# A change to a kernel

A Trainium2 kernel in raw Bass. Each change is traced through the code before it is run; then its result is given, and at the end why.

## The inputs

From the reference program:

~~~python
kernel_name = 'mk_lm_tower_d1_tok_ids768_r4_bb73b2'
~~~

The reference program's inputs, by name, type and shape:

~~~text
x: int32 [64, 128]
L0_tok_emb: float32 [50257, 192]
L0_attn_W_qkv: float32 [192, 4608]
L0_attn_b_qkv: float32 [4608]
L0_attn_W_proj: float32 [1536, 192]
L0_attn_b_proj: float32 [192]
L0_ffn_switch_w: float32 [192, 8]
L0_ffn_switch_b: float32 [8]
L0_ffn_w1: float32 [8, 192, 768]
L0_ffn_b1: float32 [8, 768]
L0_ffn_w2: float32 [8, 768, 192]
L0_ffn_b2: float32 [8, 192]
~~~

## The kernel

This version passes the check below. Parts that the changes do not touch are left out, as marked.

~~~python
from contextlib import ExitStack
import concourse.bass as bass
from concourse import mybir
ALU = mybir.AluOpType
ACT = mybir.ActivationFunctionType
AX = mybir.AxisListType
F32 = mybir.dt.float32
F16 = mybir.dt.float16
BF16 = mybir.dt.bfloat16
I32 = mybir.dt.int32
U16 = mybir.dt.uint16
U8 = mybir.dt.uint8
P = 128
B, T = 64, 128
N = B * T
D = 192
HEADS = 8
HD = HEADS * D
DH = D // 2
GT = T // HEADS
G = N // GT
TG = G // P
CG = P // GT
UNIT = 2
CU = P // UNIT
CHUNKS = (G + 1 + CG - 1) // CG
E = 8
F = 768
FC = F // P
# ... lines 30 to 32 left out
MU = MS * CG
FILLS = 8
# ... lines 35 to 41 stand in the diff
BYTES = BIG + 2
PAY = BYTES + 2 * T
def build(nc, x, emb, w_qkv, b_qkv, w_proj, b_proj, sw, sb_, w1, b1, w2, b2, out):
    ctx = ExitStack()
    with ctx:
        def sb(name, shape, dt=F32):
            return ctx.enter_context(nc.sbuf_tensor(name, shape, dt))
# ... lines 49 to 56 stand in the diff
        AREA = 2 * 3 * HD
        area = sb("area", [P, AREA])
        wqkv_s = area[0:DH + 1, :].rearrange("p (h n) -> p h n", h=2)
# ... lines 60 to 62 left out
        w1_s = sb("w1_s", [DH + 1, 2, E, F])
        w2_s = sb("w2_s", [P, FC, E, D])
        b2_s = sb("b2_s", [E, D])
        WORK = 8192
        work = sb("work", [P, WORK])
        ident = sb("ident", [P, P])
        ident_h = sb("ident_h", [P, P], F16)
# ... lines 70 to 75 stand in the diff
        iota_rb = sb("iota_rb", [P, P], F16)
        iota_1h = sb("iota_1h", [P, P], F16)
        iota_f = sb("iota_f", [P, P])
# ... lines 79 to 127 left out
        mult = sb("mult", [P, 1])
        cur = sb("cur", [P, NCOL])
        cols = sb("cols", [P, CHUNKS + 1, NCOL])
        zl = sb("zl", [P, 1])
        zl_row = sb("zl_row", [GT, P])
        emb_t = sb("emb_t", [P, D])
# ... lines 134 to 147 stand in the diff
        zero0 = sb("zero0", [P, D + 2])
        bz = zero0[:, 0:D]
# ... lines 150 to 153 left out
        banks = [ctx.enter_context(nc.psum_tensor(f"bank{i}", [P, 512], F32)) for i in range(8)]
        mm = banks[0:4]
        ps_s = banks[4:6]
        ps_t = banks[6]
        ps_m = banks[7]
        ps_y = ps_m[:, 0:D]
        ps_x = ps_m[:, D:D + P]
# ... lines 161 to 166 stand in the diff
        ps_from = ps_s[1][:, 0:FROM]
        ps_zl = ps_m[:, 0:1]
        ps_zrow = ps_m[0:GT, 8:8 + P]
# ... lines 170 to 174 left out
        used = [0]
        def cut(base, n):
            a = used[0]
            used[0] += n
            assert used[0] <= base.shape[1]
            return base[:, a:a + n]
# ... lines 181 to 184 left out
        used[0] = 0
# ... lines 186 to 190 left out
        vp = cut(work, CG * D).rearrange("p (g v) -> p g v", g=CG)
        ex = cut(work, CG * P).rearrange("p (g l) -> p g l", g=CG)
        pt = at_k[:, 0:CG * P].rearrange("p (g l) -> p g l", g=CG)
# ... lines 194 to 202 stand in the diff
        tied = cut(area, P // 2).bitcast(F16)
# ... lines 204 to 210 stand in the diff
        kept = cut(area, GT)
        z_out = cut(area, GT)
        v_h = cut(area, 1).bitcast(F16)[:, 0:1]
        sc = cut(area, 24)
        si = cut(area, 4).bitcast(I32)
        acc3 = cut(area, 3)
        add3 = cut(area, 3)
        slot_i = cut(area, 1).bitcast(I32)
# ... lines 219 to 224 stand in the diff
        s_small_in = sem("s_small_in")
        s_w1_in = sem("s_w1_in")
        s_w2_in = sem("s_w2_in")
# ... lines 228 to 269 left out
        s_bx = sem("s_bx")
        s_bx_out = sem("s_bx_out")
        s_z0_mm = sem("s_z0_mm")
        s_bz = sem("s_bz")
        s_fill_out = sem("s_fill_out")
        s_cur = sem("s_cur")
# ... lines 276 to 282 stand in the diff
        s_acc3_mm = sem("s_acc3_mm")
# ... lines 284 to 290 stand in the diff
        s_cz_mm = sem("s_cz_mm")
        s_yo_mm = sem("s_yo_mm")
# ... lines 293 to 299 left out
        s_pool_steps = sem("s_pool_steps")
        block = ctx.enter_context(nc.Block())
# ... lines 302 to 311 stand in the diff
            sp.dma_start(x_i[B:2 * B, :], x).then_inc(s_x_in, 16)
            sp.dma_start(wqkv_s[0:DH, 0, :], w_qkv[0:DH, :]).then_inc(s_wqkv_in, 16)
            sp.dma_start(wqkv_s[0:DH, 1, :], w_qkv[DH:D, :]).then_inc(s_wqkv_in, 16)
# ... lines 315 to 321 stand in the diff
            sp.wait_ge(s_counts, 1)
            n = sp.value_load(counts_i[0:1, 0:1], min_val=1, max_val=CHUNKS)
# ... lines 324 to 345 stand in the diff
        @block.gpsimd
        def _(pool):
            def iota(out_, pattern, base, mult_):
                return pool.iota(out_, pattern, base=base, channel_multiplier=mult_, allow_small_or_imprecise_dtypes=True)
            iota(row_i[:, 0:1], [[0, 1]], 0, 1)
            pool.memset(c128[:, :], 128.0)
            pool.drain().then_inc(s_rows_set, 1)
            iota(ibase[0:B, :], [[1, B]], 1, 0)
            iota(ibase[B:2 * B, :], [[1, B]], 1 + B, 0)
            pool.drain()
# ... lines 356 to 358 left out
            pool.drain()
            pool.memset(reset_g[:, :, 0:1], 0.0)
            pool.affine_select(out=ident_h[:, :], in_=ident_h[:, :], compare_op=ALU.not_equal, fill=1.0, base=0,
                               pattern=[[-1, P]], channel_multiplier=1)
            pool.drain()
            for h in range(2):
                pool.affine_select(out=before_h[B * h:B * (h + 1), :].rearrange("p (h b) -> p h b", h=2),
                                   in_=ones_h[B * h:B * (h + 1), :].rearrange("p (h b) -> p h b", h=2),
                                   compare_op=ALU.is_gt, fill=0.0, base=-h, pattern=[[1, 2], [2, B]], channel_multiplier=-2)
                iota(gid_h[B * h:B * (h + 1), :], [[1, TG]], 1 + TG * h, 2 * TG)
            pool.drain()
            pool.drain().then_inc(s_order, 1)
# ... lines 371 to 373 left out
            iota(iota_ru[:, :], [[1, CU], [0, UNIT]], 1, 0)
            iota(iota_rb[:, :], [[CG, CG], [0, GT]], 1, 0)
# ... lines 376 to 381 stand in the diff
            pool.memset(zero0[:, :], 0.0)
            pool.memset(cz[:, :], 0.0)
            pool.drain()
            pool.memset(halfm[0:CU, :], -2.0)
            pool.memset(halfm[CU:P, :], -1.0)
            pool.drain()
# ... lines 388 to 392 left out
            pool.drain()
            pool.memset(xt[DH:DH + 1, 0, :], 1.0)
            pool.memset(xft[DH:DH + 1, 0, :], 1.0)
            pool.drain()
# ... lines 397 to 399 left out
            pool.affine_select(out=ident[:, :], in_=ident[:, :], compare_op=ALU.not_equal, fill=1.0, base=0,
                               pattern=[[-1, P]], channel_multiplier=1)
            pool.affine_select(out=lead_h[:, :].rearrange("p (h u) -> p h u", h=2), in_=lead_h[:, :].rearrange("p (h u) -> p h u", h=2),
                               compare_op=ALU.not_equal, fill=1.0, base=0, pattern=[[0, 2], [-UNIT, CU]], channel_multiplier=1)
            pool.drain().then_inc(s_consts, 1)
# ... lines 405 to 416 left out
            pool.drain()
            pool.tensor_tensor(slot_of[:, 3:4], slot_of[:, 0:1], slot_of[:, 2:3], ALU.add)
            pool.drain()
            pool.tensor_scalar(units[:, :, :], unit_of[:, :, :], slot_of[:, 3:4], None, ALU.is_equal)
            pool.tensor_scalar(others[:, :, :], others[:, :, :], slot_of[:, 1:2], -1e30, ALU.is_equal, ALU.mult)
            pool.drain()
            pool.tensor_scalar(unit_of[:, :, :], units[:, :, :], -1.0, 1.0, ALU.mult, ALU.add)
            pool.drain()
            pool.tensor_tensor(others[:, :, :], others[:, :, :],
                               unit_of[:, :, :].rearrange("p (o j) k -> p o (j k)", o=1).to_broadcast([MU, MS, P]), ALU.mult)
            pool.drain().then_inc(s_mask, 1)
            def deviation(s, count):
                pool.wait_ge(s_var, count)
                pool.sem_inc(s_pool_steps, 1)
                pool.tensor_scalar(s[:, 9:10], s[:, 7:8], EPS, None, ALU.add)
                pool.drain()
# ... lines 433 to 435 left out
            with pool.Fori(0, n) as c:
                pool.wait_ge(s_id, c + 1)
                pool.sem_inc(s_pool_steps, 1)
# ... lines 439 to 445 stand in the diff
                pool.sem_inc(s_pool_steps, 1)
                pool.wait_ge(s_fill_out, 16 * FILLS)
                pool.indirect_dma_start(out_halves, bass.IndirectOffsetOnAxis(ap=slot_i[:, 0:1], axis=0), yo, None,
# ... lines 449 to 457 left out
            pool.sem_inc(s_pool_steps, 1)
# ... lines 459 to 461 left out
        def _(se):
            se.dma_start(bproj_s[:, :], b_proj.rearrange("(o n) -> o n", o=1)).then_inc(s_small_in, 16)
            se.dma_start(wsw_s[0:DH, :, :], sw.rearrange("(h p) e -> p h e", h=2)).then_inc(s_small_in, 16)
            se.dma_start(wsw_s[DH:DH + 1, 0, :], sb_.rearrange("(o n) -> o n", o=1)).then_inc(s_small_in, 16)
            se.dma_start(wproj_s[:, :, :], w_proj.rearrange("(j p) d -> p j d", p=DH)).then_inc(s_wproj_in, 16)
            se.dma_start(w1_s[0:DH, 0, :, :], w1[:, 0:DH, :].rearrange("e p f -> p e f")).then_inc(s_w1_in, 16)
            x_bytes = x_i.bitcast(U8).rearrange("p (t k) -> p t k", k=4)
            se.wait_ge(s_x_in, 32)
            for t in range(TG):
                se.activation(pay[:, t, BYTES:BYTES + T], x_bytes[:, :, 1], ACT.Copy, scale=256.0)
                last = se.copy(pay[:, t, BYTES + T:PAY], x_bytes[:, :, 0])
# ... lines 473 to 475 left out
            with se.Fori(0, n) as c:
# ... lines 477 to 482 left out
                se.wait_ge(s_act_tiles, c * 9 + 12)
                se.dma_start(v_d, vn).then_inc(s_v_stored, 16)
                for i in range(4):
                    k = 3 + 2 * i
                    se.wait_ge(s_tile_mm, c * 15 + k + 1)
                    se.copy(qt[:, i % 2, :, 4 * (i // 2):4 * (i // 2) + 4, :].rearrange("p g j r -> p j g r"),
                            mm[k % 4][0:DH, :].rearrange("p (j g r) -> p j g r", j=4, g=CG)).then_inc(s_act_tiles, 1)
                se.wait_ge(s_v_stored, c * 16 + 16)
# ... lines 491 to 493 left out
                for half in range(2):
                    se.wait_ge(s_max, c * 2 + half + 1)
                    for g in range(4 * half, 4 * half + 4):
                        last = se.activation(ex[:, g, :], ps_s[half][:, P * (g % 4):P * (g % 4 + 1)], ACT.Exp, bias=sm[:, 1, g:g + 1])
                    last.then_inc(s_exp, 1)
                for half in range(2):
                    se.wait_ge(s_pt_mm, c * 2 + half + 1)
                    se.copy(pt[:, 4 * half:4 * half + 4, :].rearrange("p g a -> p (g a)"), ps_t[:, :]).then_inc(s_pt, 1)
                for i in range(2):
                    k = 11 + 2 * i
                    se.wait_ge(s_tile_mm, c * 15 + k + 1)
                    se.copy(ot[:, 0, :, 64 * i:64 * i + 64].rearrange("p j (g r) -> p g j r", r=GT),
# ... lines 506 to 516 stand in the diff
                    se.copy(yo[:, 4 * i * D:(4 * i + 2) * D], mm[2 * i][:, 0:2 * D]).then_inc(s_yo_act, 1)
            se.wait_ge(s_az, n)
            se.copy(zt[:, 10:GT, :], az[:, :].rearrange("p (r d) -> p r d", r=1).to_broadcast([P, GT - 10, D])).then_inc(s_zt_act, 1)
            se.nop()
        @block.tensor
        def _(pe):
# ... lines 523 to 531 left out
            for t in range(TG):
                last = pe.matmul(ps_s[0][:, 0:3], ones_h[:, :], cls[:, :, t], start=t == 0, stop=t == TG - 1)
            last.then_inc(s_rank_mm, 1)
# ... lines 535 to 537 left out
            def run_idle(k):
                for i in range(k):
                    pe.matmul(mm[3][:, :], ones_h[:, :], pay[:, :, :].rearrange("p t k -> p (t k)")[:, 0:512], start=True, stop=True)
# ... lines 541 to 544 left out
            def bank_left(c, k):
                prev = LEFT[k]
                base = 0 if k < 4 else 1
# ... lines 548 to 555 left out
            with pe.Fori(0, n) as c:
                pe.wait_ge(s_pick, c + 1)
                for t in range(TG):
                    pe.matmul(ps_from, pick[:, t, :], pay[:, t, 0:FROM], start=t == 0, stop=t == TG - 1)
                    last = pe.matmul(ps_row, pick[:, t, :], pay[:, t, FROM:PAY], start=t == 0, stop=t == TG - 1)
# ... lines 561 to 579 left out
                for i in range(8):
# ... lines 581 to 583 left out
                    for j in range(4):
                        a = which * HD + (4 * jb + j) * D + half * DH
                        o_ = mm[k % 4][0:DH, P * j:P * (j + 1)]
                        pe.matmul(o_, wqkv_s[:, 0, a:a + DH], xt[:, 0, :], start=True, stop=False)
                        last = pe.matmul(o_, wqkv_s[0:DH, 1, a:a + DH], xt[0:DH, 1, :], start=False, stop=True)
# ... lines 589 to 594 left out
                for half in range(2):
                    pe.matmul(ps_s[half][:, :], sides[:, half, :], others[:, :, :].rearrange("p s n -> p (s n)"), start=True, stop=False,
                              skip_group_check=True)
                    for g in range(4 * half, 4 * half + 4):
                        o_ = ps_s[half][:, P * (g % 4):P * (g % 4 + 1)]
                        for h in range(2):
                            last = pe.matmul(o_, qt[:, h, g, :, :].rearrange("p j r -> p (j r)"),
# ... lines 602 to 604 left out
                for half in range(2):
                    pe.wait_ge(s_p, c * 2 + half + 1)
                    pe.wait_ge(s_pt, c * 2 + half + 1)
                    for g in range(4 * half, 4 * half + 4):
                        last = pe.transpose(ps_t[:, P * (g % 4):P * (g % 4 + 1)], ex[:, g, :], ident[:, :])
                    last.then_inc(s_pt_mm, 1)
                pe.wait_ge(s_v_moved, c * 128 + 256)
                for i in range(4):
# ... lines 613 to 616 left out
                    for g in range(4 * gq, 4 * gq + 4):
                        last = pe.matmul(mm[k % 4][0:DH, P * (g % 4):P * (g % 4 + 1)],
                                         vp[:, g, half * DH:(half + 1) * DH], pt[:, g, :], start=True, stop=True)
                    last.then_inc(s_tile_mm, 1)
# ... lines 621 to 625 left out
                for j in range(HEADS):
                    for half in range(2):
                        last = pe.matmul(ps_y, ot[:, half, j, :], wproj_s[:, 2 * j + half, :],
                                         start=False, stop=j == HEADS - 1 and half == 1)
                last.then_inc(s_y_mm, 1)
                run_idle(11)
                pe.wait_ge(s_xf, c + 1)
                turn_rows(xf, ps_x, ps_x2).then_inc(s_xft_mm, 1)
# ... lines 634 to 660 stand in the diff
                    r = 2 * i + a
                    last = pe.matmul(mm[i][:, D * a:D * (a + 1)], lhs[:, 2 * r:2 * r + 2, :].rearrange("p h u -> p (h u)"), rhs,
# ... lines 663 to 700 stand in the diff
                for i in range(4):
                    rows_out(i, sel_k, acc, True).then_inc(s_yo_mm, 1)
            pe.nop()
        @block.vector
        def _(dve):
            def then(ins):
                dve.drain()
# ... lines 708 to 794 left out
            with dve.Fori(0, n) as c:
# ... lines 796 to 837 left out
                for i in range(4):
                    k = 4 + 2 * i
                    dve.wait_ge(s_tile_mm, c * 15 + k + 1)
                    dve.tensor_copy(kt[:, i % 2, :, 4 * (i // 2):4 * (i // 2) + 4, :].rearrange("p g j r -> p j g r"),
                                    mm[k % 4][0:DH, :].rearrange("p (j g r) -> p j g r", j=4, g=CG)).then_inc(s_dve_tiles, 1)
                dve.wait_ge(s_mrow_mm, c + 1)
                dve.tensor_copy(mrow[:, :], ps_t[:, 0:P]).then_inc(s_mrow, 1)
# ... lines 845 to 859 left out
                for i in range(2):
                    k = 12 + 2 * i
                    dve.wait_ge(s_tile_mm, c * 15 + k + 1)
                    dve.tensor_copy(ot[:, 1, :, 64 * i:64 * i + 64].rearrange("p j (g r) -> p g j r", r=GT),
                                    mm[k % 4][0:DH, :].rearrange("p (g j r) -> p g j r", g=4, j=HEADS)).then_inc(s_dve_tiles, 1)
                dve.wait_ge(s_y_mm, c + 1)
                then(dve.tensor_tensor(h1[:, :], h_cur[:, :], ps_y, ALU.add))
                dve.wait_ge(s_bx_out, c * 32 + 32)
                norm(xf, h1[:, :], st2, c * 2 + 2).then_inc(s_xf, 1)
                dve.wait_ge(s_xft_mm, c + 1)
                turned(xft).then_inc(s_xft, 1)
                dve.wait_ge(s_l_mm, c + 1)
                then(dve.tensor_reduce(rt[:, 0:1], ps_l, AX.X, ALU.max))
                dve.tensor_scalar(rt[:, 1:2], rt[:, 0:1], -1.0, None, ALU.mult)
                dve.tensor_scalar(rt[:, 24:32], ps_l, rt[:, 0:1], float(E), ALU.is_lt, ALU.mult).then_inc(s_lmax, 1)
# ... lines 875 to 885 stand in the diff
                dve.sem_inc(s_bz, 1)
            dve.memset(acc3, 0.0)
# ... lines 888 to 909 stand in the diff
                with dve.Fori(0, n) as c:
                    then(dve.tensor_copy(src, cols[:, bass.ds(c + 1, 1), 0:8].rearrange("p o k -> p (o k)")))
                    then(dve.tensor_scalar(tmp_a, gb, src[:, 2:3], None, ALU.is_gt))
                    then(dve.scalar_tensor_tensor(out=tmp_a, in0=pb, scalar=src[:, 0:1], in1=tmp_a, op0=ALU.is_equal, op1=ALU.mult))
                    then(dve.scalar_tensor_tensor(out=tmp_a, in0=pb, scalar=src[:, 0:1], in1=tmp_a, op0=ALU.is_lt, op1=ALU.add))
# ... lines 915 to 918 left out
                dve.scalar_tensor_tensor(out=tied, in0=rb, scalar=route, in1=tmp_a, op0=ALU.is_equal, op1=ALU.mult).then_inc(s_ahead, 1)
# ... lines 920 to 924 left out
                dve.tensor_scalar(sc[:, 4:5], p0, prob, many, ALU.is_lt, ALU.mult)
                dve.tensor_tensor(tie_p, tie_p, same, ALU.mult)
                then(dve.scalar_tensor_tensor(out=more, in0=more, scalar=float(GT), in1=over_p, op0=ALU.mult, op1=ALU.add))
# ... lines 928 to 938 stand in the diff
                then(dve.tensor_scalar(room, room, -1.0, float(CAP), ALU.mult, ALU.add))
                then(dve.scalar_tensor_tensor(out=paired(kept), in0=halves(ps_t[:, 0:GT]), scalar=room, in1=halves(zrow), op0=ALU.is_lt, op1=ALU.mult))
# ... lines 941 to 943 left out
                lead_ps = ps_t[:, GT + 1:GT + 2]
                dve.wait_ge(s_moved, (n + j) * 16)
# ... lines 946 to 959 stand in the diff
                dve.tensor_scalar(left, tot3[:, 0:1], -1.0, float(CAP), ALU.mult, ALU.add)
                then(dve.tensor_tensor(both, tot3[:, 1:2], mz[:, :], ALU.add))
                then(dve.tensor_scalar(left, left, 0.0, both, ALU.max, ALU.min))
                then(dve.tensor_tensor(si[:, 0:1], left, tot3[:, 2:3], ALU.subtract))
# ... lines 964 to 970 stand in the diff
                                              accum_out=sc[0:GT, 18:19]))
                dve.tensor_scalar(sc[:, 15:16], sc[:, 13:14], -NOWHERE, NOWHERE, ALU.mult, ALU.add)
                dve.tensor_scalar(sc[0:GT, 16:17], pcol[0:GT, :], part[0:GT, :], None, ALU.is_lt)
                then(dve.tensor_scalar(sc[0:GT, 19:20], sc[0:GT, 18:19], float(GT), pcol[0:GT, :], ALU.mult, ALU.add))
                dve.scalar_tensor_tensor(out=zslot_i, in0=sc[:, 13:14], scalar=sc[:, 14:15], in1=sc[:, 15:16], op0=ALU.mult, op1=ALU.add)
# ... lines 976 to 985 stand in the diff
                dve.drain().then_inc(s_az, 1)
                for i in range(2):
                    dve.wait_ge(s_yo_mm, j * 4 + 2 * i + 2)
                    dve.tensor_copy(yo[:, (4 * i + 2) * D:(4 * i + 4) * D], mm[2 * i + 1][:, 0:2 * D]).then_inc(s_yo_dve, 1)
                then(dve.tensor_copy(cur[:, :], cols[:, bass.ds(j + 1, 1), :].rearrange("p o k -> p (o k)")))
                dve.sem_inc(s_cur, 1)
            dve.tensor_copy(zt[:, 0:10, :], az[:, :].rearrange("p (r d) -> p r d", r=1).to_broadcast([P, 10, D])).then_inc(s_zt_dve, 1)
# ... lines 993 to 1009 left out
~~~

## The check

Each version is built for the chip and then run in the instruction-level simulator with its race detector on. The run must end, and the outputs must be finite and agree with the reference within bounds. A version can fail by a data race, a semaphore race, a deadlock, NaN or inf, wrong values, a read of memory that it has not written, or a refusal by the build. The simulator fills memory that was never written with NaN and refuses most reads of bytes that still belong to an earlier tile.

## Change 1, to the kernel above

~~~diff
--- before.py
+++ after.py
@@ -35,7 +35,10 @@
 EPS = 1e-5
 NOWHERE = 65536.0
 PAD = 65535
-NCOL = 24
+NCOL = 28
+TILE = 32
+SLOTS = 12 * TILE
+SPARE = 3
 GID, RANKZ, KIND = GT, GT + 1, GT + 2
 FROM = GT + 4
 BIG = FROM + GT
@@ -49,8 +52,7 @@
         def sem(name):
             return ctx.enter_context(nc.semaphore(name))
         v_d = nc.dram_tensor("v_d", (P, HD), F32, kind="Internal").ap()
-        bx_d = nc.dram_tensor("bx_d", (CHUNKS * P, 2 * D), F32, kind="Internal").ap()
-        xft_d = nc.dram_tensor("xft_d", (CHUNKS * DH, 2 * P), F32, kind="Internal").ap()
+        bx_d = nc.dram_tensor("bx_d", (CHUNKS * P, 2 * D + 1), F32, kind="Internal").ap()
         out_rows = out.rearrange("b t d -> (b t) d")
         out_halves = out.rearrange("b (g r) d -> (b g) (r d)", r=HALF)
         out_groups = out.rearrange("b (g r) d -> (b g) (r d)", r=GT)
@@ -70,6 +72,9 @@
         ones = sb("ones", [P, P])
         ones_h = sb("ones_h", [P, P], F16)
         before_h = sb("before_h", [P, P], F16)
+        lower_h = sb("lower_h", [P, P], F16)
+        iota_s = sb("iota_s", [P, SLOTS], F16)
+        pcol3 = sb("pcol3", [P, 3])
         first = sb("first", [P, P])
         lead_h = sb("lead_h", [P, P], F16)
         iota_ru = sb("iota_ru", [P, P], F16)
@@ -134,14 +139,20 @@
         h_cur = sb("h_cur", [P, D])
         h1 = sb("h1", [P, D])
         xn = sb("xn", [P, D])
-        bx = sb("bx", [P, 2 * D + 2])
+        bx = sb("bx", [P, 2 * D + 3])
         xf = bx[:, 0:D]
-        bm = bx[:, D:2 * D]
+        bm = bx[:, D + 1:2 * D + 1]
+        bx_p = bx[:, 2 * D + 1:2 * D + 2]
+        bx_r = bx[:, 2 * D + 2:2 * D + 3]
         xt = sb("xt", [DH + 1, 2, P])
         xft = sb("xft", [DH + 1, 2, P])
         st = sb("st", [P, 12])
         st2 = sb("st2", [P, 12])
         rt = sb("rt", [P, 40])
+        onehot = sb("onehot", [P, E], F16)
+        spill = sb("spill", [P, 4, E])
+        place_s = sb("place_s", [P, 6])
+        extra_i = sb("extra_i", [1, SPARE], I32)
         sm = sb("sm", [P, 4, CG])
         mrow = sb("mrow", [P, P])
         mdiag = sb("mdiag", [P, P])
@@ -161,6 +172,10 @@
         ps_x2 = ps_m[:, D + P:D + 2 * P]
         ps_l = ps_m[:, D + 2 * P:D + 2 * P + E]
         ps_z0 = ps_m[:, 0:D + 2]
+        ps_cum = ps_m[:, D + 16:D + 16 + E]
+        ps_cnt = ps_m[:, D + 16 + E:D + 16 + 2 * E]
+        ps_o = ps_m[:, 0:D]
+        ps_acc = ps_s[0][:, 0:D]
         ps_rank = ps_m[:, 0:3 * TG]
         ps_tot = ps_m[:, 32:35]
         ps_row = ps_t[:, 0:PAY - FROM]
@@ -194,9 +209,14 @@
         ot = at_q[0:DH, :].rearrange("p (h j t) -> p h j t", h=2, j=HEADS)
         used[0] = 0
         hg = cut(area, 2 * F).rearrange("p (a f) -> p a f", a=2)
+        ht = cut(area, F).rearrange("p (f s) -> p f s", f=FC)
+        xs = cut(area, 2 * SLOTS)[0:DH + 1, :].rearrange("p (h s) -> p h s", h=2)
+        perm = cut(area, SLOTS)
+        back = cut(area, 3 * P).rearrange("p (g t) -> p g t", g=3)
+        o_sb = cut(area, 3 * D).rearrange("p (g d) -> p g d", g=3)
+        xp = cut(area, D)
         acc = cut(area, D)
         yo = cut(area, HALF * D)
-        zt = cut(area, GT * D).rearrange("p (r d) -> p r d", r=GT)
         sel_b = cut(area, GT * CU).rearrange("p (s u) -> p s u", s=GT)
         sel_k = cut(area, GT * CU).rearrange("p (s u) -> p s u", s=GT)
         ahead = cut(area, P // 2).bitcast(F16)
@@ -204,7 +224,6 @@
         tmp_a = cut(area, P)
         tmp_b = cut(area, P)
         src = cut(area, 8)
-        w8 = cut(area, E)
         turned_e = cut(area, P)[0:E, :]
         zexc = cut(area, GT // 2).bitcast(F16)
         zinc = cut(area, GT)
@@ -219,6 +238,10 @@
         zslot_i = cut(area, 1).bitcast(I32)
         bslot_i = cut(area, 1).bitcast(I32)
         zsel = cut(area, P)[0:GT, :]
+        used[0] = 0
+        w1_x = cut(work, SPARE * 2 * F)[0:DH + 1, :].rearrange("p (t h f) -> p t h f", t=SPARE, h=2)
+        w2_x = cut(work, SPARE * FC * D).rearrange("p (t f d) -> p t f d", t=SPARE, f=FC)
+        zt = work[:, 0:GT * D].rearrange("p (r d) -> p r d", r=GT)
         s_x_in = sem("s_x_in")
         s_wqkv_in = sem("s_wqkv_in")
         s_wproj_in = sem("s_wproj_in")
@@ -276,7 +299,22 @@
         s_cur_in = sem("s_cur_in")
         s_turn_mm = sem("s_turn_mm")
         s_onehot = sem("s_onehot")
-        s_b2_mm = sem("s_b2_mm")
+        s_route = sem("s_route")
+        s_cnt_mm = sem("s_cnt_mm")
+        s_perm = sem("s_perm")
+        s_extra = sem("s_extra")
+        s_xs_mm = sem("s_xs_mm")
+        s_xs_act = sem("s_xs_act")
+        s_xs_dve = sem("s_xs_dve")
+        s_back = sem("s_back")
+        s_w1_x = sem("s_w1_x")
+        s_w2_x = sem("s_w2_x")
+        s_ht_mm = sem("s_ht_mm")
+        s_ht_act = sem("s_ht_act")
+        s_ht_dve = sem("s_ht_dve")
+        s_o_act = sem("s_o_act")
+        s_o_dve = sem("s_o_dve")
+        s_acc_mm = sem("s_acc_mm")
         s_ahead = sem("s_ahead")
         s_ahead_mm = sem("s_ahead_mm")
         s_acc3 = sem("s_acc3")
@@ -284,7 +322,6 @@
         s_h_mm = sem("s_h_mm")
         s_hg = sem("s_hg")
         s_o_mm = sem("s_o_mm")
-        s_o_read = sem("s_o_read")
         s_sel_b = sem("s_sel_b")
         s_sel_k = sem("s_sel_k")
         s_c = sem("s_c")
@@ -302,10 +339,9 @@
         @block.sync
         def _(sp):
             sp.sem_inc(s_v_moved, 128)
-            sp.sem_inc(s_bx_out, 32)
+            sp.sem_inc(s_bx_out, 16)
             sp.sem_inc(s_pt, 1)
-            sp.sem_inc(s_cur_in, 32)
-            sp.sem_inc(s_o_read, 2)
+            sp.sem_inc(s_cur_in, 16)
             sp.sem_inc(s_yo_act, 2)
             sp.sem_inc(s_yo_dve, 2)
             sp.dma_start(x_i[0:B, :], x).then_inc(s_x_in, 16)
@@ -315,7 +351,8 @@
             sp.dma_start(wqkv_s[DH:DH + 1, 0, :], b_qkv.rearrange("(o n) -> o n", o=1)).then_inc(s_wqkv_in, 16)
             sp.wait_ge(s_moved, 16)
             sp.dma_start(w1_s[0:DH, 1, :, :], w1[:, DH:D, :].rearrange("e p f -> p e f")).then_inc(s_w1_in, 16)
-            sp.dma_start(w1_s[DH:DH + 1, 0, :, :], b1.rearrange("(o e) f -> o e f", o=1)).then_inc(s_w1_in, 16)
+            for h in range(2):
+                sp.dma_start(w1_s[DH:DH + 1, h, :, :], b1.rearrange("(o e) f -> o e f", o=1)).then_inc(s_w1_in, 16)
             sp.dma_start(b2_s[:, :], b2).then_inc(s_w2_in, 16)
             for f in range(FC):
                 sp.dma_start(w2_s[:, f, :, :], w2.rearrange("e (c p) d -> c p e d", p=P)[f]).then_inc(s_w2_in, 16)
@@ -324,22 +361,20 @@
             with sp.Fori(0, n) as c:
                 sp.wait_ge(s_bx, c + 1)
                 sp.sem_inc(s_sp_steps, 1)
-                sp.dma_start(bx_d[bass.ds(c * P, P), :], bx[:, 0:2 * D]).then_inc(s_bx_out, 16)
-                sp.dma_start(xft_d[bass.ds(c * DH, DH), :], xft[0:DH, :, :].rearrange("p h t -> p (h t)")).then_inc(s_bx_out, 16)
+                sp.dma_start(bx_d[bass.ds(c * P, P), :], bx[:, 0:2 * D + 1]).then_inc(s_bx_out, 16)
             sp.wait_ge(s_bz, n)
             sp.sem_inc(s_sp_steps, 1)
             for i in range(FILLS):
                 rows = N // FILLS
                 sp.dma_start(out_rows[i * rows:(i + 1) * rows, :].rearrange("(p r) d -> p r d", p=P),
                              bz.rearrange("p (r d) -> p r d", r=1).to_broadcast([P, rows // P, D])).then_inc(s_fill_out, 16)
-            sp.wait_ge(s_bx_out, n * 32 + 32)
+            sp.wait_ge(s_bx_out, n * 16 + 16)
             sp.sem_inc(s_sp_steps, 1)
             with sp.Fori(0, n) as j:
                 sp.wait_ge(s_yo_mm, j * 4 + 4)
                 sp.sem_inc(s_sp_steps, 1)
-                sp.dma_start(bx[:, 0:2 * D], bx_d[bass.ds(j * P, P), :]).then_inc(s_cur_in, 16)
-                sp.dma_start(xft[0:DH, :, :].rearrange("p h t -> p (h t)"), xft_d[bass.ds(j * DH, DH), :]).then_inc(s_cur_in, 16)
-            sp.wait_ge(s_cur_in, n * 32 + 32)
+                sp.dma_start(bx[:, 0:2 * D + 1], bx_d[bass.ds(j * P, P), :]).then_inc(s_cur_in, 16)
+            sp.wait_ge(s_cur_in, n * 16 + 16)
             sp.sem_inc(s_sp_steps, 1)
             sp.wait_ge(s_fill_out, 16 * FILLS)
             sp.nop()
@@ -376,6 +411,11 @@
             iota(iota_1h[:, :], [[1, P]], 1, 0)
             iota(iota_c[:, :, :], [[0, 2], [1, T]], 1, 0)
             iota(iota_f[:, :], [[1, P]], 0, 0)
+            iota(iota_s[:, :], [[1, SLOTS]], 0, 0)
+            iota(pcol3[:, :], [[P, 3]], 0, 1)
+            pool.memset(bx[:, D:D + 1], 1.0)
+            pool.affine_select(out=lower_h[:, :], in_=ones_h[:, :], compare_op=ALU.is_gt, fill=0.0, base=0,
+                               pattern=[[1, P]], channel_multiplier=-1)
             iota(pcol[:, :], [[0, 1]], 0, 1)
             pool.memset(m16[:, :], 0.0)
             pool.memset(flags[:, :], 0.0)
@@ -439,7 +479,13 @@
                 pool.indirect_dma_start(emb_t[:, :], None, emb, bass.IndirectOffsetOnAxis(ap=idi[:, 0:1], axis=0)).then_inc(s_moved, 16)
                 deviation(st, c * 2 + 1)
                 deviation(st2, c * 2 + 2)
+            pool.wait_ge(s_w2_in, 16 * (FC + 1))
             with pool.Fori(0, n) as j:
+                pool.wait_ge(s_extra, j + 1)
+                for t in range(SPARE):
+                    e = pool.value_load(extra_i[0:1, t:t + 1], min_val=0, max_val=E - 1)
+                    last = pool.tensor_copy(w2_x[:, t, :, :], w2_s[:, :, bass.ds(e, 1), :].rearrange("p f e d -> p f (e d)"))
+                last.then_inc(s_w2_x, 1)
                 pool.wait_ge(s_yo_act, j * 2 + 4)
                 pool.sem_inc(s_pool_steps, 1)
                 pool.wait_ge(s_yo_dve, j * 2 + 4)
@@ -506,11 +552,36 @@
                             mm[k % 4][0:DH, :].rearrange("p (g j r) -> p g j r", g=4, j=HEADS)).then_inc(s_act_tiles, 1)
                 se.wait_ge(s_lmax, c + 1)
                 se.activation(rt[:, 8:16], ps_l, ACT.Exp, bias=rt[:, 1:2], accum_out=rt[:, 2:3]).then_inc(s_lexp, 1)
+            def spare_first(t):
+                e = se.value_load(extra_i[0:1, t:t + 1], min_val=0, max_val=E - 1)
+                return se.copy(w1_x[:, t, :, :], w1_s[:, :, bass.ds(e, 1), :].rearrange("p h e f -> p h (e f)"))
+            def gelu(j, g):
+                for i in range(2):
+                    se.wait_ge(s_h_mm, j * 6 + 2 * g + i + 1)
+                    se.activation(hg[:, g % 2, 384 * i:384 * (i + 1)], mm[2 * (g % 2) + i][:, 0:384], ACT.Gelu).then_inc(s_hg, 1)
+            def hidden_turned(j, g, parts):
+                for i in range(parts):
+                    se.wait_ge(s_ht_mm, j * 6 + 2 * g + i + 1)
+                    se.copy(ht[:, 3 * i:3 * i + 3, :].rearrange("p f s -> p (f s)"), ps_s[i][:, 0:384]).then_inc(s_ht_act, 1)
+            def out_stored(j, g):
+                se.wait_ge(s_o_mm, j * 3 + g + 1)
+                se.copy(o_sb[:, g, :], ps_o).then_inc(s_o_act, 1)
+            se.wait_ge(s_w1_in, 64)
             with se.Fori(0, n) as j:
-                for e in range(E):
-                    for i in range(2):
-                        se.wait_ge(s_h_mm, j * 16 + 2 * e + i + 1)
-                        se.activation(hg[:, e % 2, 384 * i:384 * (i + 1)], mm[2 * (e % 2) + i][:, 0:384], ACT.Gelu).then_inc(s_hg, 1)
+                se.wait_ge(s_xs_mm, j + 1)
+                se.copy(xs[0:DH, 0, :], ps_s[0][0:DH, 0:SLOTS]).then_inc(s_xs_act, 1)
+                se.wait_ge(s_extra, j + 1)
+                for t in range(SPARE - 1):
+                    spare_first(t)
+                gelu(j, 0)
+                spare_first(SPARE - 1).then_inc(s_w1_x, 1)
+                hidden_turned(j, 0, 2)
+                gelu(j, 1)
+                gelu(j, 2)
+                out_stored(j, 0)
+                hidden_turned(j, 1, 2)
+                out_stored(j, 1)
+                hidden_turned(j, 2, 1)
                 se.wait_ge(s_moved, (n + j) * 16)
                 for i in range(2):
                     se.wait_ge(s_yo_mm, j * 4 + 2 * i + 1)
@@ -634,27 +705,43 @@
                 pe.wait_ge(s_xft, c + 1)
                 pe.matmul(ps_l, xft[:, 0, :], wsw_s[:, 0, :], start=True, stop=False)
                 pe.matmul(ps_l, xft[0:DH, 1, :], wsw_s[0:DH, 1, :], start=False, stop=True).then_inc(s_l_mm, 1)
+                run_idle(5)
+                pe.wait_ge(s_route, c + 1)
+                pe.matmul(ps_cum, lower_h[:, :], onehot[:, :], start=True, stop=True)
+                pe.matmul(ps_cnt, ones_h[:, :], onehot[:, :], start=True, stop=True).then_inc(s_cnt_mm, 1)
+                pe.wait_ge(s_bx, c + 1)
+                pe.matmul(ps_z0, first[:, :], bx[:, D + 1:2 * D + 3], start=True, stop=True).then_inc(s_z0_mm, 1)
                 run_idle(8)
-                pe.wait_ge(s_bx, c + 1)
-                pe.matmul(ps_z0, first[:, :], bx[:, D:2 * D + 2], start=True, stop=True).then_inc(s_z0_mm, 1)
-            pe.wait_ge(s_w1_in, 48)
+            pe.wait_ge(s_w1_in, 64)
             pe.wait_ge(s_w2_in, 16 * (FC + 1))
-            def hidden(j, e):
+            def first_of(g, t, h, i):
+                k_ = DH + h
+                fs = slice(384 * i, 384 * (i + 1))
+                return w1_s[0:k_, h, 4 * g + t, fs] if g < 2 else w1_x[0:k_, t, h, fs]
+            def second_of(g, t, f):
+                return w2_s[:, f, 4 * g + t, :] if g < 2 else w2_x[:, t, f, :]
+            def tiles(g):
+                return 4 if g < 2 else SPARE
+            def hidden(g):
                 for i in range(2):
-                    if e > 1:
-                        pe.wait_ge(s_hg, j * 16 + 2 * (e - 2) + i + 1)
-                    bank = mm[2 * (e % 2) + i]
+                    bank = mm[2 * (g % 2) + i]
+                    for h in range(2):
+                        for t in range(tiles(g)):
+                            a = P * g + TILE * t
+                            last = pe.matmul(bank[TILE * t:TILE * (t + 1), 0:384], xs[0:DH + h, h, a:a + TILE], first_of(g, t, h, i),
+                                             start=h == 0, stop=h == 1)
+                    last.then_inc(s_h_mm, 1)
+            def turn_hidden(j, g):
+                for i in range(2):
+                    pe.wait_ge(s_hg, j * 6 + 2 * g + i + 1)
                     for f in range(3):
-                        fs = slice(P * (3 * i + f), P * (3 * i + f + 1))
-                        o_ = bank[:, P * f:P * (f + 1)]
-                        pe.matmul(o_, w1_s[:, 0, e, fs], xft[:, 0, :], start=True, stop=False)
-                        last = pe.matmul(o_, w1_s[0:DH, 1, e, fs], xft[0:DH, 1, :], start=False, stop=True)
-                    last.then_inc(s_h_mm, 1)
-            def expert_out(j, e):
-                pe.wait_ge(s_hg, j * 16 + 2 * e + 2)
-                pe.wait_ge(s_o_read, j * 8 + e + 1)
+                        last = pe.transpose(ps_s[i][:, P * f:P * (f + 1)], hg[:, g % 2, P * (3 * i + f):P * (3 * i + f + 1)], ident[:, :])
+                    last.then_inc(s_ht_mm, 1)
+            def expert_out(g):
                 for f in range(FC):
-                    last = pe.matmul(ps_s[e % 2][:, 0:D], hg[:, e % 2, P * f:P * (f + 1)], w2_s[:, f, e, :], start=f == 0, stop=f == FC - 1)
+                    for t in range(tiles(g)):
+                        last = pe.matmul(ps_o[TILE * t:TILE * (t + 1), :], ht[:, f, TILE * t:TILE * (t + 1)], second_of(g, t, f),
+                                         start=f == 0, stop=f == FC - 1)
                 last.then_inc(s_o_mm, 1)
             def rows_out(i, lhs, rhs, opened):
                 for a in range(2):
@@ -663,38 +750,51 @@
                                      start=not opened and a == 0, stop=opened, skip_group_check=True)
                 return last
             with pe.Fori(0, n) as j:
-                pe.wait_ge(s_cur_in, j * 32 + 32)
+                pe.wait_ge(s_cur_in, j * 16 + 16)
                 pe.wait_ge(s_yo_act, j * 2 + 2)
                 pe.wait_ge(s_yo_dve, j * 2 + 2)
-                hidden(j, 0)
+                pe.wait_ge(s_perm, j + 1)
+                pe.matmul(ps_s[0][0:DH, 0:SLOTS], bx[:, 0:DH], perm, start=True, stop=True)
+                pe.matmul(ps_s[1][0:DH + 1, 0:SLOTS], bx[:, DH:D + 1], perm, start=True, stop=True).then_inc(s_xs_mm, 1)
                 pe.wait_ge(s_cur, j + 1)
-                for i in range(3):
-                    last = pe.transpose(ps_t[:, P * i:P * (i + 1)], cur[:, i:i + 1].to_broadcast([P, P]), ident[:, :])
+                for i, k in enumerate((0, 1, 2, 24)):
+                    last = pe.transpose(ps_t[:, P * i:P * (i + 1)], cur[:, k:k + 1].to_broadcast([P, P]), ident[:, :])
                 last.then_inc(s_turn_mm, 1)
-                hidden(j, 1)
-                pe.wait_ge(s_onehot, j + 1)
-                pe.matmul(ps_m[:, 0:D], turned_e[:, :], b2_s[:, :], start=True, stop=True).then_inc(s_b2_mm, 1)
-                expert_out(j, 0)
-                hidden(j, 2)
+                pe.wait_ge(s_xs_act, j + 1)
+                pe.wait_ge(s_xs_dve, j + 1)
+                hidden(0)
+                hidden(1)
+                turn_hidden(j, 0)
+                pe.wait_ge(s_w1_x, j + 1)
+                hidden(2)
+                pe.wait_ge(s_ht_act, j * 5 + 2)
+                expert_out(0)
                 pe.wait_ge(s_ahead, j + 1)
                 pe.matmul(ps_t[:, 0:GT], tied[:, :], zexc[:, :], start=True, stop=True)
                 pe.matmul(ps_t[:, GT:GT + 1], ahead[:, :], ones_h[:, 0:1], start=True, stop=True)
                 pe.matmul(ps_t[:, GT + 1:GT + 2], lead_h[:, :], v_h[:, :], start=True, stop=True).then_inc(s_ahead_mm, 1)
-                expert_out(j, 1)
-                hidden(j, 3)
+                turn_hidden(j, 1)
+                pe.wait_ge(s_ht_act, j * 5 + 4)
+                pe.wait_ge(s_o_act, j * 2 + 1)
+                expert_out(1)
                 pe.wait_ge(s_acc3, j + 1)
                 pe.matmul(ps_t[:, GT + 2:GT + 5], ones[:, :], acc3, start=True, stop=True).then_inc(s_acc3_mm, 1)
-                expert_out(j, 2)
-                for e in range(4, E):
-                    hidden(j, e)
-                    expert_out(j, e - 1)
+                turn_hidden(j, 2)
                 pe.wait_ge(s_sel_b, j + 1)
-                pe.wait_ge(s_hg, j * 16 + 14)
-                rows_out(0, sel_b, bm, False)
-                rows_out(1, sel_b, bm, False)
-                expert_out(j, E - 1)
-                rows_out(2, sel_b, bm, False)
-                rows_out(3, sel_b, bm, False)
+                for i in range(4):
+                    rows_out(i, sel_b, bm, False)
+                pe.wait_ge(s_w2_x, j + 1)
+                pe.wait_ge(s_ht_act, j * 5 + 5)
+                pe.wait_ge(s_ht_dve, j + 1)
+                pe.wait_ge(s_o_act, j * 2 + 2)
+                expert_out(2)
+                pe.wait_ge(s_onehot, j + 1)
+                pe.wait_ge(s_back, j + 1)
+                pe.matmul(ps_acc, turned_e[:, :], b2_s[:, :], start=True, stop=False)
+                pe.matmul(ps_acc, back[:, 0, :], o_sb[:, 0, :], start=False, stop=False)
+                pe.matmul(ps_acc, back[:, 1, :], o_sb[:, 1, :], start=False, stop=False)
+                pe.wait_ge(s_o_dve, j + 1)
+                pe.matmul(ps_acc, back[:, 2, :], o_sb[:, 2, :], start=False, stop=True).then_inc(s_acc_mm, 1)
                 pe.wait_ge(s_c, j + 1)
                 pe.wait_ge(s_sel_k, j + 1)
                 pe.matmul(ps_m[:, 256:256 + D], first[:, :], acc, start=True, stop=True).then_inc(s_cz_mm, 1)
@@ -875,11 +975,31 @@
                 dve.drain()
                 then(dve.tensor_tensor(rt[:, 24:32], rt[:, 24:32], iota_f[:, 0:E], ALU.add))
                 then(dve.tensor_reduce(cur[:, 1:2], rt[:, 24:32], AX.X, ALU.min))
-                dve.tensor_copy(bx[:, 2 * D + 1:2 * D + 2], cur[:, 1:2])
+                dve.tensor_scalar(onehot[:, :], iota_f[:, 0:E], cur[:, 1:2], None, ALU.is_equal).then_inc(s_route, 1)
+                dve.tensor_copy(bx_r, cur[:, 1:2])
                 dve.wait_ge(s_lexp, c + 1)
                 then(dve.reciprocal(cur[:, 0:1], rt[:, 2:3]))
-                dve.tensor_copy(bx[:, 2 * D:2 * D + 1], cur[:, 0:1])
+                dve.tensor_copy(bx_p, cur[:, 0:1])
                 dve.scalar_tensor_tensor(out=bm, in0=xf, scalar=cur[:, 0:1], in1=h1[:, :], op0=ALU.mult, op1=ALU.add).then_inc(s_bx, 1)
+                base, spare_base, at_s, jump, shift, offs_s = (place_s[:, k:k + 1] for k in range(6))
+                more_t, upto, below, part_s = (spill[:, k, :] for k in range(4))
+                dve.tensor_scalar(base, cur[:, 1:2], float(TILE), None, ALU.mult)
+                dve.tensor_scalar(spare_base, cur[:, 1:2], -float(TILE), float(TILE * (E - 1)), ALU.mult, ALU.add)
+                dve.wait_ge(s_cnt_mm, c + 1)
+                then(dve.tensor_scalar(more_t, ps_cnt, float(TILE), None, ALU.is_gt))
+                then(dve.scalar_tensor_tensor(out=more_t, in0=ps_cnt, scalar=float(2 * TILE), in1=more_t, op0=ALU.is_gt, op1=ALU.add))
+                dve.scalar_tensor_tensor(out=part_s, in0=ps_cum, scalar=1.0, in1=onehot[:, :], op0=ALU.mult, op1=ALU.mult, accum_out=at_s)
+                then(dve.scalar_tensor_tensor(out=more_t, in0=ps_cnt, scalar=float(3 * TILE), in1=more_t, op0=ALU.is_gt, op1=ALU.add))
+                then(dve.tensor_tensor_scan(upto, ones[:, 0:E], more_t, 0.0, ALU.mult, ALU.add))
+                then(dve.tensor_tensor(below, upto, more_t, ALU.subtract))
+                then(dve.scalar_tensor_tensor(out=part_s, in0=below, scalar=float(TILE), in1=onehot[:, :], op0=ALU.mult, op1=ALU.mult, accum_out=jump))
+                then(dve.tensor_tensor(shift, jump, spare_base, ALU.add))
+                then(dve.scalar_tensor_tensor(out=offs_s, in0=at_s, scalar=float(TILE), in1=shift, op0=ALU.is_ge, op1=ALU.mult))
+                then(dve.scalar_tensor_tensor(out=cur[:, 24:25], in0=at_s, scalar=base, in1=offs_s, op0=ALU.add, op1=ALU.add))
+                for t in range(SPARE):
+                    last = dve.scalar_tensor_tensor(out=part_s, in0=upto, scalar=t + 0.5, in1=ones[:, 0:E], op0=ALU.is_lt, op1=ALU.mult,
+                                                    accum_out=cur[:, 25 + t:26 + t])
+                    dve.drain()
                 dve.tensor_copy(cols[:, bass.ds(c + 1, 1), :].rearrange("p o k -> p (o k)"), cur[:, :])
                 dve.wait_ge(s_z0_mm, c + 1)
                 then(dve.scalar_tensor_tensor(out=zero0[:, :], in0=ps_z0, scalar=cur[:, 7:8], in1=zero0[:, :], op0=ALU.mult, op1=ALU.add))
@@ -888,22 +1008,21 @@
             dve.drain().then_inc(s_cur, 1)
             prob, route, gid, many, zb, us, lead = (cur[:, k:k + 1] for k in range(7))
             zrow = cur[:, 8:8 + GT]
-            pb, rb, gb = (ps_t[:, P * i:P * (i + 1)] for i in range(3))
+            pb, rb, gb, sb_t = (ps_t[:, P * i:P * (i + 1)] for i in range(4))
             def paired(a):
                 return a.rearrange("p (r h) -> p h r", h=2)
             def halves(a):
                 return a.rearrange("p (h r) -> p h r", h=2)
-            def add_expert(j, e):
-                dve.drain()
-                dve.wait_ge(s_o_mm, j * 8 + e + 1)
-                return dve.scalar_tensor_tensor(out=acc, in0=ps_s[e % 2][:, 0:D], scalar=w8[:, e:e + 1], in1=acc, op0=ALU.mult, op1=ALU.add)
             with dve.Fori(0, n) as j:
-                dve.tensor_scalar(w8, iota_f[:, 0:E], route, prob, ALU.is_equal, ALU.mult)
+                dve.tensor_scalar(perm, iota_s[:, :], cur[:, 24:25], None, ALU.is_equal).then_inc(s_perm, 1)
+                dve.tensor_scalar(extra_i[:, :], cur[0:1, 25:25 + SPARE], float(E - 1), None, ALU.min).then_inc(s_extra, 1)
                 dve.tensor_copy(v_h, lead)
                 dve.tensor_copy(paired(z_out), halves(zrow))
                 dve.memset(ahead, 0.0)
                 then(dve.tensor_tensor_scan(zinc, over(ones[:, 0:1], [GT]), zrow, 0.0, ALU.mult, ALU.add))
                 dve.tensor_tensor(zexc, zinc, zrow, ALU.subtract)
+                dve.wait_ge(s_xs_mm, j + 1)
+                dve.tensor_copy(xs[:, 1, :], ps_s[1][0:DH + 1, 0:SLOTS]).then_inc(s_xs_dve, 1)
                 dve.wait_ge(s_turn_mm, j + 1)
                 dve.tensor_scalar(turned_e, rb[0:E, :], pcol[0:E, :], None, ALU.is_equal).then_inc(s_onehot, 1)
                 dve.drain()
@@ -928,11 +1047,11 @@
                 dve.tensor_tensor(more, more, same, ALU.mult)
                 dve.tensor_tensor(add3[:, 0:1], sc[:, 4:5], same, ALU.mult)
                 dve.tensor_tensor(add3[:, 1:2], tie_p, many, ALU.mult)
-                dve.wait_ge(s_cur_in, j * 32 + 32)
-                dve.wait_ge(s_b2_mm, j + 1)
-                then(dve.tensor_tensor(acc, ps_m[:, 0:D], xf, ALU.subtract))
-                dve.tensor_scalar(acc, acc, prob, None, ALU.mult)
-                add_expert(j, 0).then_inc(s_o_read, 1)
+                for g in range(3):
+                    last = dve.tensor_scalar(back[:, g, :], sb_t, pcol3[:, g:g + 1], None, ALU.is_equal)
+                last.then_inc(s_back, 1)
+                dve.wait_ge(s_cur_in, j * 16 + 16)
+                dve.tensor_scalar(xp, xf, prob, None, ALU.mult)
                 dve.wait_ge(s_ahead_mm, j + 1)
                 room = sc[:, 5:6]
                 then(dve.tensor_tensor(room, ps_t[:, GT:GT + 1], more, ALU.add))
@@ -946,14 +1065,11 @@
                 dve.tensor_scalar(sc[:, 7:8], lead_ps, 0.0, NOWHERE, ALU.is_equal, ALU.mult)
                 then(dve.tensor_scalar(sc[:, 8:9], lead_ps, 2.0, halfm[:, :], ALU.mult, ALU.add))
                 dve.tensor_tensor(slot_i, sc[:, 7:8], sc[:, 8:9], ALU.add).then_inc(s_acc3, 1)
-                add_expert(j, 1).then_inc(s_o_read, 1)
                 units_b = iota_f[:, 0:CU].rearrange("p (o u) -> p o u", o=1).to_broadcast([P, GT, CU])
                 dve.scalar_tensor_tensor(out=sel_b, in0=units_b, scalar=us, in1=over(z_out.rearrange("p (s o) -> p s o", o=1), [GT, CU]),
                                          op0=ALU.is_equal, op1=ALU.mult).then_inc(s_sel_b, 1)
-                add_expert(j, 2).then_inc(s_o_read, 1)
                 dve.scalar_tensor_tensor(out=sel_k, in0=units_b, scalar=us, in1=over(kept.rearrange("p (s o) -> p s o", o=1), [GT, CU]),
                                          op0=ALU.is_equal, op1=ALU.mult).then_inc(s_sel_k, 1)
-                add_expert(j, 3).then_inc(s_o_read, 1)
                 dve.wait_ge(s_acc3_mm, j + 1)
                 tot3 = ps_t[:, GT + 2:GT + 5]
                 left, both, whole, part = (sc[:, k:k + 1] for k in (9, 10, 11, 12))
@@ -964,7 +1080,6 @@
                 dve.tensor_scalar(si[:, 1:2], si[:, 0:1], 4, None, ALU.arith_shift_right)
                 then(dve.tensor_scalar(si[:, 2:3], si[:, 0:1], GT - 1, None, ALU.bitwise_and))
                 then(dve.tensor_copy(sc[:, 11:13], si[:, 1:3]))
-                add_expert(j, 4).then_inc(s_o_read, 1)
                 dve.tensor_scalar(sc[:, 13:14], pcol[:, :], whole, None, ALU.is_lt)
                 dve.tensor_scalar(sc[:, 14:15], zl[:, :], -1.0, None, ALU.add)
                 then(dve.scalar_tensor_tensor(out=zsel, in0=iota_f[0:GT, :], scalar=whole[0:GT, :], in1=zl_row[:, :], op0=ALU.is_equal, op1=ALU.mult,
@@ -976,10 +1091,12 @@
                 dve.tensor_scalar(sc[0:GT, 17:18], sc[0:GT, 16:17], -NOWHERE, NOWHERE, ALU.mult, ALU.add)
                 then(dve.tensor_scalar(sc[0:GT, 19:20], sc[0:GT, 19:20], -float(GT), None, ALU.add))
                 dve.scalar_tensor_tensor(out=bslot_i[0:GT, :], in0=sc[0:GT, 16:17], scalar=sc[0:GT, 19:20], in1=sc[0:GT, 17:18], op0=ALU.mult, op1=ALU.add)
-                add_expert(j, 5).then_inc(s_o_read, 1)
-                add_expert(j, 6).then_inc(s_o_read, 1)
-                add_expert(j, 7).then_inc(s_o_read, 1)
-                dve.drain().then_inc(s_c, 1)
+                dve.wait_ge(s_ht_mm, j * 6 + 6)
+                dve.tensor_copy(ht[:, 3:6, :].rearrange("p f s -> p (f s)"), ps_s[1][:, 0:384]).then_inc(s_ht_dve, 1)
+                dve.wait_ge(s_o_mm, j * 3 + 3)
+                dve.tensor_copy(o_sb[:, 2, :], ps_o).then_inc(s_o_dve, 1)
+                dve.wait_ge(s_acc_mm, j + 1)
+                dve.scalar_tensor_tensor(out=acc, in0=ps_acc, scalar=prob, in1=xp, op0=ALU.mult, op1=ALU.subtract).then_inc(s_c, 1)
                 dve.wait_ge(s_cz_mm, j + 1)
                 then(dve.scalar_tensor_tensor(out=cz[:, :], in0=ps_m[:, 256:256 + D], scalar=cur[:, 7:8], in1=cz[:, :], op0=ALU.mult, op1=ALU.add))
                 dve.tensor_tensor(az[:, :], cz[:, :], bz, ALU.add)
~~~

### Trace

1. The diff, hunk by hunk.
 - Constants: NCOL 24 to 28; TILE 32, SLOTS 384, SPARE 3.
 - DRAM: bx_d widened to 2D+1 columns, xft_d removed.
 - SBUF: new lower_h, iota_s, pcol3, onehot, spill, place_s, extra_i; bx gets a column D, and bm, bx_p, bx_r move.
 - PSUM: names ps_cum, ps_cnt, ps_o in ps_m, ps_acc in ps_s[0].
 - Cuts: ht, xs, perm, back, o_sb, xp in area; w1_x, w2_x and zt in work.
 - Semaphores: s_route to s_acc_mm added; s_b2_mm, s_o_read removed.
 - sync: seeds of s_bx_out and s_cur_in 32 to 16; b1 loaded into both halves; one DMA per trip instead of two; final waits rescaled.
 - gpsimd: new constants, and w2_x copies in the j loop.
 - scalar: xs, w1_x, gelu, ht and o_sb work.
 - tensor: count matmuls, slot matmuls, new expert schedule.
 - vector: slot placement in the c loop; perm, extra_i, xs, back, xp, ht, o_sb and acc in the j loop.

2. Space in the cuts. HALF is 8, from the four pieces of yo. The old large cuts are hg 1536, acc 192, yo 1536, zt 3072, sel_b and sel_k 2048, total 8384 columns. The new ones are hg 1536, ht 768, xs 768, perm 384, back 384, o_sb 576, xp 192, acc 192, yo 1536, sel 2048, again 8384, and w8 frees 8 more. In work, w1_x takes 3·2·768 = 4608 and w2_x takes 3·6·192 = 3456, giving 8064 of 8192. Both cuts fit.

3. Slot arithmetic. `lower_h` keeps ones where f - p > 0, so ps_cum is the count of earlier tokens of the same expert. For at < 32 the slot is 32e + at. For at ≥ 32 the shift is 32·below + 224 - 32e, so the slot is at + 224 + 32·below; at = 32 and below = 0 gives 256, the first spare. Four spare tiles would need 4·33 = 132 tokens against 128, so three suffice. extra_i counts the experts with upto < t + 0.5 and is clamped at 7. The placement is right.

4. Legality of the new expert matmuls. Outputs start at partitions 0, 32, 64, 96, which the Trainium skill's TensorE page lists as column tile positions. Moving widths of 384 and 192 floats stay in one 2 KiB bank. K is 96 for h = 0 and 97 for h = 1; the bias row sits in the h = 1 half, loaded by the new b1 DMA. s_w1_in receives 1 + 1 + 2 DMAs = 64, as waited. The pool copies touch SBUF only. These close.

5. Readers of PSUM in the c loop. ps_cum and ps_cnt use ps_m columns 208 to 223, beyond D + 2 = 194 for ps_z0. Both are single matmul groups. DVE waits `s_cnt_mm` before reading them. PE then writes ps_z0 into the same bank, after only `pe.wait_ge(s_bx, c + 1)`. Could DVE be reading ps_cnt while PE writes ps_z0? DVE increments s_bx with bm before it waits s_cnt_mm and reads ps_cnt, so nothing holds the ps_z0 matmul back until those reads end. The skill's PSUM page says two engines in one bank and quadrant collide even at disjoint columns. This is a possible fault in the c loop, but it lies after the instruction that produces s_bx, so whether DVE reaches that point has to be counted.

6. Counts of s_cur_in. The seed is 16, one DMA adds 16 per trip, PE waits 16j + 16 and DVE waits 16j + 16. For j = 0 that is 16, met by the seed; for j = 1 it is 32, met by the first load; the final wait is 16n + 16. Consistent.

7. Counts of s_bx_out. Before the change: `sp.sem_inc(s_bx_out, 32)` and two DMAs, 32 per trip. After it: `sp.sem_inc(s_bx_out, 16)` and one DMA, `sp.dma_start(bx_d[...], bx[:, 0:2 * D + 1]).then_inc(s_bx_out, 16)`. The end wait became n·16 + 16. Is there another reader? The vector block has, just before the second norm, `dve.wait_ge(s_bx_out, c * 32 + 32)`. That line sits between `s_y_mm` and `norm(xf, ...)`, in the printed stretch before line 875; no hunk touches it, since the hunk preceding line 875 ends in the tensor block.

8. First trip by hand, c = 0. s_bx_out holds 16 from the seed. DVE reaches the wait and needs 0·32 + 32 = 32. The only further printed increment comes from sync after `sp.wait_ge(s_bx, c + 1)`, which needs s_bx = 1. s_bx is incremented by DVE on the bm instruction, after norm, s_xf, the transposes and the logits, all behind the same wait. So DVE waits for sync, and sync waits for DVE.

9. Could anything else break the ring? The end-of-kernel wait in sync only reads the semaphore, and the fills follow the sync loop. The old seed of 32 alone satisfied the old wait at c = 0, which agrees with no hidden extra seed. A middle trip would need 32c + 32 against a possible 16c + 16, so the wait never fits the new rate. With n at least 1 by `min_val=1`, the first trip always runs. PE then sits at `pe.wait_ge(s_xf, 1)` after its idle matmuls, and scalar sits at `s_lmax`.

10. Back to step 5: the ps_z0 against ps_cnt overlap needs s_bx to be incremented, and step 8 shows that never happens. It cannot be reached in this version.

11. Remaining places, briefly. zt shares columns 0 to 3071 with w1_x; its scalar writer waits `s_az` n, which lies behind s_acc_mm and so behind the last hidden(2). Pool's w2_x copies wait s_extra, which DVE gives only after the first phase. Rows 96 to 127 of the third hidden group hold finite values left by group 0. None of these precedes the stall.

12. Weighing: the unchanged DVE wait with the halved seed and rate is certain on every schedule and is met in the first chunk, ahead of the possible PSUM collision on ps_m. The build has no printed reason to refuse. The forecast is a hang on s_bx_out at c = 0.

Verdict before the run: it deadlocks (chance of passing: 3 in 100).

### Result

The version deadlocked.

~~~text
DeadlockException: Deadlock detected!
simulate(): machine quiescent with 43 timeline(s) still parked — deadlock:
  core 0 I-1428: parked on SemWait { wait: SyncWait { sync_type: semaphore, id: 149, ant_name: Some("s_bx_out"), wait_mode: sem_ge_reg, wait_value: None, wait_reg: Some("DVE_tmp_1425") }, receive_overhead_ns: 7 }
  core 0 I-268: parked on SemWait { wait: SyncWait { sync_type: semaphore, id: 123, ant_name: Some("s_var"), wait_mode: sem_ge_reg, wait_value: None, wait_reg: Some("Pool_tmp_265") }, receive_overhead_ns: 8 }
  core 0 I-477: parked on SemWait { wait: SyncWait { sync_type: semaphore, id: 146, ant_name: Some("s_lmax"), wait_mode: sem_ge_reg, wait_value: None, wait_reg: Some("Activation_tmp_390") }, receive_overhead_ns: 8 }
  core 0 I-919: parked on SemWait { wait: SyncWait { sync_type: semaphore, id: 142, ant_name: Some("s_xf"), wait_mode: sem_ge_reg, wait_value: None, wait_reg: Some("PE_tmp_637") }, receive_overhead_ns: 29 }
[cut]
~~~

## Trying a fix

Steps 7 and 8 found this fault. The message's first entry, I-1428 with register `DVE_tmp_1425`, is the wait on `s_bx_out`. The entries on `s_xf` and `s_lmax` are step 9's stalled followers. This repair restates the wait at 16 per trip.

~~~diff
--- before.py
+++ after.py
@@ -965,5 +965,5 @@
                 dve.wait_ge(s_y_mm, c + 1)
                 then(dve.tensor_tensor(h1[:, :], h_cur[:, :], ps_y, ALU.add))
-                dve.wait_ge(s_bx_out, c * 32 + 32)
+                dve.wait_ge(s_bx_out, c * 16 + 16)
                 norm(xf, h1[:, :], st2, c * 2 + 2).then_inc(s_xf, 1)
                 dve.wait_ge(s_xft_mm, c + 1)
~~~

The seed gives 16 for c = 0, and each store adds 16 before the next trip overwrites `bx`, so every wait is met exactly. `s_cur_in` already has the new rate. What remains is code never reached before: `ps_z0` may be written while DVE reads `ps_cnt` in the same bank, at disjoint columns, and the whole expert phase is untested. Its printed counts and buffer reuse agree, so a pass is more likely than not. Chance of passing: 76 in 100.

The patched version failed with a data race.

~~~text
PsumBankConflict: PSUM bank conflict (core 0): PE WRITE(bank7) and the earlier Activation READ(bank7) both use PSUM bank 7, partitions 0-31, and nothing orders them: the earlier instruction is Activation instruction #43 and engine PE is only synchronized with Activation instructions through #42. Two engines may not access one 2048-byte PSUM bank within the same 32-partition quadrant at the same time, reads included and whether or not their bytes overlap (here partitions 0-127 on Activation and 0-127 on PE): the bank is one single-ported RAM per partition and the hardware does not arbitrate. On trn2 the NEFF runs to completion and NRT reports TRAINIUM_NC_ERROR_TYPE_PSUM_COLLISION (NRT_EXEC_COMPLETED_WITH_ERR, code 1004), a colliding read can return corrupted data and a colliding Activation or DVE write is mostly dropped; measured for every pairing of a PE write, an Activation read or write and a DVE read or write in one block, clean across quadrants and across banks. Order the two with a semaphore wait, or put them on different banks. (neuron-cc's scheduler fences such pairs, in a pas
~~~

### A second try, on top of the first

The first fault is gone; one it hid now shows. PE writes bank 7 while Activation instruction #43 may still read it. Bank 7 is `ps_m`; the only printed Activation read of it before the expert phase is the Exp over `ps_l`, ending in `s_lexp`. The new `ps_cum` matmul waits only `s_route`, which DVE gives before waiting `s_lexp`. The cut message names no line. The same slip stands twice more. `ps_z0` follows `s_bx`, given before DVE reads `ps_cum` and `ps_cnt` in bank 7. The matmuls after `s_ahead` write `ps_t`, bank 6, while DVE may still read `sb_t` for `back`. A repair must order each write and those reads, one way or the other, or put the two on different banks; this one orders each write after the reads: wait `s_lexp`, give `s_bx` on a drain after the last count read, and wait `s_back` earlier.

~~~diff
--- before.py
+++ after.py
@@ -708,4 +708,5 @@
                 run_idle(5)
                 pe.wait_ge(s_route, c + 1)
+                pe.wait_ge(s_lexp, c + 1)
                 pe.matmul(ps_cum, lower_h[:, :], onehot[:, :], start=True, stop=True)
                 pe.matmul(ps_cnt, ones_h[:, :], onehot[:, :], start=True, stop=True).then_inc(s_cnt_mm, 1)
@@ -771,4 +772,5 @@
                 expert_out(0)
                 pe.wait_ge(s_ahead, j + 1)
+                pe.wait_ge(s_back, j + 1)
                 pe.matmul(ps_t[:, 0:GT], tied[:, :], zexc[:, :], start=True, stop=True)
                 pe.matmul(ps_t[:, GT:GT + 1], ahead[:, :], ones_h[:, 0:1], start=True, stop=True)
@@ -981,5 +983,5 @@
                 then(dve.reciprocal(cur[:, 0:1], rt[:, 2:3]))
                 dve.tensor_copy(bx_p, cur[:, 0:1])
-                dve.scalar_tensor_tensor(out=bm, in0=xf, scalar=cur[:, 0:1], in1=h1[:, :], op0=ALU.mult, op1=ALU.add).then_inc(s_bx, 1)
+                dve.scalar_tensor_tensor(out=bm, in0=xf, scalar=cur[:, 0:1], in1=h1[:, :], op0=ALU.mult, op1=ALU.add)
                 base, spare_base, at_s, jump, shift, offs_s = (place_s[:, k:k + 1] for k in range(6))
                 more_t, upto, below, part_s = (spill[:, k, :] for k in range(4))
@@ -990,5 +992,6 @@
                 then(dve.scalar_tensor_tensor(out=more_t, in0=ps_cnt, scalar=float(2 * TILE), in1=more_t, op0=ALU.is_gt, op1=ALU.add))
                 dve.scalar_tensor_tensor(out=part_s, in0=ps_cum, scalar=1.0, in1=onehot[:, :], op0=ALU.mult, op1=ALU.mult, accum_out=at_s)
-                then(dve.scalar_tensor_tensor(out=more_t, in0=ps_cnt, scalar=float(3 * TILE), in1=more_t, op0=ALU.is_gt, op1=ALU.add))
+                dve.scalar_tensor_tensor(out=more_t, in0=ps_cnt, scalar=float(3 * TILE), in1=more_t, op0=ALU.is_gt, op1=ALU.add)
+                dve.drain().then_inc(s_bx, 1)
                 then(dve.tensor_tensor_scan(upto, ones[:, 0:E], more_t, 0.0, ALU.mult, ALU.add))
                 then(dve.tensor_tensor(below, upto, more_t, ALU.subtract))
~~~

Each write now follows the last read it could meet. No ring forms: PE gives `s_cnt_mm` before it waits `s_bx`, Activation needs only `s_lmax` for the Exp, and DVE writes `back` before it waits `s_ahead_mm`. Every count stays at one per trip, and the drain also covers `bm`, `bx_p` and `bx_r`. The other expert-phase banks look ordered; the risk is in left-out lines and in values not yet compared. Chance of passing: 77 in 100.

The patched version passed the check.

The pass shows that the restated wait and the three bank orders are enough together; none of the three orders was tested alone, and no version ran on a chip. The patch cures the faults and keeps the change. It gives up overlap: count matmuls with the Exp, `ps_z0` and the `bx_d` store with the count reads, and the `s_ahead` matmuls with `back`. The first forecast's "buffer reuse agree" was false: `ps_t` was rewritten with `sb_t` still to be read.

## Why change 1 failed

A wait needs enough increments that do not depend on it; before the change the seed of 32 met the first one. The second rule, from the Trainium skill's PSUM page, forbids two engines in one bank and quadrant at once, even at disjoint columns. Before the change PE's next `ps_m` write followed `s_bx`, then behind `s_lexp` and the last read. A chip would hang at the first fault.

The trace in hindsight. The forecast was right, and steps 7 and 8 decided it. One number in step 3 is false: "Four spare tiles would need 4·33 = 132 tokens". One expert may spill several times, and a single expert reaches four at 129. That still exceeds 128, so three spares suffice. Step 9 places a wait wrongly: sync's last wait on `s_bx_out` stands before its second loop, not at the end of the kernel. Its argument does not turn on that.

Step 9 foresaw the parked waits on `s_xf` and `s_lmax`. Step 5 rightly saw that nothing holds `ps_z0` back from the count reads. It missed the earlier overlap in the same bank, `ps_cum` written while the Exp may read `ps_l`, and step 11 missed `sb_t` in `ps_t`. The second run's message fits the first of these, by bank 7 and an Activation read, though it names no line and some Activation lines are left out; the other overlaps are read from the code and were mended before any run could report them.

The patched version's pass bears out steps 2, 4 and 6 and the count of `s_w1_in`, and shows no fault at the places that step 11 lists.

To carry over. When a change alters a semaphore's seed or its increments per trip, list every wait on that semaphore on every engine, unchanged lines included, and compute the need of the first trip and of a later one against what can arrive before each. When it adds a PSUM read or write, list the other engines' reads and writes of that bank in the same quadrants and find the chain of waits that orders each pair.
